# A change to a kernel

A Trainium2 kernel in raw Bass. Each change is traced through the code before it is run; then its result is given, and at the end why.

## The inputs

From the reference program:

~~~python
kernel_name = 'mk_macaron_d1_jaxref_r8_d56d55'
_drawn_inputs = setup_inputs
def setup_inputs(seed: int=0):
    np.random.seed(seed)
    _w = jnp.asarray
    def _L0_attn_setup():
        import jax, jax.numpy as jnp
        import numpy as np
        import math
        N_EMBD = 128
        N_HEAD = 16
        BLOCK_SIZE = 128
        B, T = (4, 128)
        key = jax.random.key(seed)
        ks = jax.random.split(key, 7)
        C = N_EMBD
        return {'x': jax.random.normal(ks[0], (B, T, C), dtype=jnp.float32), 'Wqk': jax.random.normal(ks[1], (C, 2 * C), dtype=jnp.float32) * 0.02, 'bqk': jnp.zeros((2 * C,), dtype=jnp.float32), 'Wgate': jax.random.normal(ks[2], (C, N_HEAD), dtype=jnp.float32) * 0.02, 'bgate': jnp.zeros((N_HEAD,), dtype=jnp.float32), 'Wproj': jax.random.normal(ks[3], (C, C), dtype=jnp.float32) * 0.02, 'bproj': jnp.zeros((C,), dtype=jnp.float32)}
    _L0_attn_in = _L0_attn_setup()
    def _L0_ffn_setup():
        import jax, jax.numpy as jnp
        import numpy as np
        B, T, D, E = (4, 128, 128, 8)
        HD = 4 * D
        key = jax.random.key(seed)
        k1, k2, k3, k4 = jax.random.split(key, 4)
        std = 0.5 * D ** (-0.5)
        bound = 3.0 ** 0.5 * std
        x = jax.random.normal(k1, (B, T, D), dtype=jnp.float32)
        router_w = jax.random.normal(k2, (E, D), dtype=jnp.float32) * 0.02
        expert_fc = jax.random.uniform(k3, (E, D, HD), dtype=jnp.float32, minval=-bound, maxval=bound)
        expert_proj = jax.random.normal(k4, (E, D, HD), dtype=jnp.float32) * 0.02
        return {'x': x, 'router_w': router_w, 'expert_fc': expert_fc, 'expert_proj': expert_proj}
    _L0_ffn_in = _L0_ffn_setup()
    _d = {'L0_attn_x': _L0_attn_in['x'], 'L0_attn_Wqk': _L0_attn_in['Wqk'], 'L0_attn_bqk': _L0_attn_in['bqk'], 'L0_attn_Wgate': _L0_attn_in['Wgate'], 'L0_attn_bgate': _L0_attn_in['bgate'], 'L0_attn_Wproj': _L0_attn_in['Wproj'], 'L0_attn_bproj': _L0_attn_in['bproj'], 'L0_ffn_router_w': _L0_ffn_in['router_w'], 'L0_ffn_expert_fc': _L0_ffn_in['expert_fc'], 'L0_ffn_expert_proj': _L0_ffn_in['expert_proj']}
    _x0 = _d['L0_attn_x']
    _d['L0_attn_x'] = jax.random.normal(jax.random.fold_in(jax.random.key(seed), 1), (8, 512, 128), dtype=_x0.dtype)
    del _x0
    return _d
def setup_inputs(seed=0):
    import zlib
    import numpy as np
    out = dict(_drawn_inputs(seed))
    spreads = {'L0_attn_bqk': (0.0, 0.8), 'L0_attn_bgate': (0.0, 0.8), 'L0_attn_bproj': (0.0, 0.1)}
    factors = {'L0_attn_Wqk': 8.0, 'L0_attn_Wgate': 8.0, 'L0_attn_Wproj': 8.0}
    for name, (base, spread) in spreads.items():
        noise = np.random.default_rng([zlib.crc32(name.encode()), seed]).standard_normal(out[name].shape)
        drawn = base * np.exp(spread * noise) if base else spread * noise
        out[name] = jnp.asarray(drawn.astype(out[name].dtype))
    for name, factor in factors.items():
        out[name] = (out[name] * factor).astype(out[name].dtype)
    return out
~~~

## The kernel

This version passes the check below. Parts that the changes do not touch are left out, as marked.

~~~python
import concourse.bass as bass
from concourse import mybir
from contextlib import ExitStack
B, T, C = 8, 512, 128
N_TILES = B * T // 128
N_HEADS, HEAD = 16, 8
WINDOWS = [max(4, 128 // 2 ** h) for h in range(N_HEADS)]
DENSE = 4
LIGHT = N_HEADS - DENSE
LC = LIGHT * HEAD
SHIFTS = 4
E, HID = 8, 512
KT = HID // 128
SEG = ((slice(0, 12), slice(12, N_TILES)), (slice(0, 20), slice(20, N_TILES)))
SEG_TILES = [[s.stop - s.start for s in segs] for segs in SEG]
MOST = max(max(n) for n in SEG_TILES)
NBS = [[n + E - 1 for n in ns] for ns in SEG_TILES]
BLOCK0 = [(0, n[0]) for n in NBS]
NB = sum(NBS[0])
SCALE = HEAD ** -0.5
# ... lines 21 to 24 left out
HV = HEAD + 1
LQ, DK, LK = 0, LC, LC + DENSE * HV
GL = LK + LC
QKG = GL + N_HEADS
# ... lines 29 to 35 left out
ROW = 2 * C + 1
# ... lines 37 to 54 left out
def macaron(nc, x_in, w_qkg, b_qkg, w_q4, w_k4, b_q4, b_k4, w_proj, b_proj, w_router, w_fc, w_out, consts, out):
# ... lines 56 to 59 left out
    with ctx:
        def sb(name, shape, dt=f32):
            return ctx.enter_context(nc.sbuf_tensor(name, shape, dt))
# ... lines 63 to 66 left out
        xn, x, token = rows[:, :, 0:C], rows[:, :, C:2 * C], rows[:, :, 2 * C]
        late = sb("late", [128, N_TILES * C + 2 * DENSE * 256])
        yg = late[:, 0:N_TILES * C].rearrange("p (n c) -> p n c", c=C)
        P = late[:, N_TILES * C:].rearrange("p (u s k) -> p u s k", u=2, k=128)
        xid = late[:, 0:NB * (C + 1)].rearrange("p (n c) -> p n c", c=C + 1)
        sq = sb("sq", [128, LN_TILES, C])
# ... lines 73 to 77 left out
        wo = sb("wo", [128, E, KT, C])
        wqkg = sb("wqkg", [128, QKG])
        bqkg = sb("bqkg", [128, QKG])
        wq4 = sb("wq4", [128, 128])
        wk4 = sb("wk4", [128, 128])
        bq4 = sb("bq4", [128, DENSE])
        bk4 = sb("bk4", [128, 1])
        wproj = sb("wproj", [128, C])
        bproj = sb("bproj", [128, C])
# ... lines 87 to 101 left out
        before = sb("before", [128, E * MOST])
# ... lines 103 to 115 left out
        xs = sb("xs", [128, 2, C])
# ... lines 117 to 119 left out
        ys = sb("ys", [128, 2, C])
        no_token = hT[:, :, :, :].rearrange("p v k c -> p (v k c)")[:, 0:ROW]
        xb = sb("xb", [128, 4, C])
# ... lines 123 to 126 left out
        qkg = sb("qkg", [128, 2, 4, QKG])
        ks = sb("ks", [128, 2, SHIFTS, 4, LC])
        ks4 = sb("ks4", [128, 2, SHIFTS, 4, HEAD])
        prod = sb("prod", [128, SHIFTS, 4, LC])
        prod4 = sb("prod4", [128, SHIFTS, 4, HEAD])
        part = sb("part", [128, SHIFTS, 4, LC])
        part4 = sb("part4", [128, SHIFTS, 4, HEAD])
# ... lines 134 to 138 left out
        osh = sb("osh", [128, 4, LC])
        o4 = sb("o4", [128, 4 * HEAD])
        nmax = sb("nmax", [128, 4, DENSE])
        PT = sb("PT", [128, 2, SLOTS, 128])
        v_side = sb("v_side", [128, 2, 3, (DENSE - 1) * HV])
# ... lines 144 to 153 left out
        rows_d = nc.dram_tensor("rows_d", [NB * 128, C], f32, kind="Internal")
        late_rows_d = nc.dram_tensor("late_rows_d", [NB * 128, ROW], f32, kind="Internal")
        y_d = nc.dram_tensor("y_d", [NB * 128, C], f32, kind="Internal")
        k_d = nc.dram_tensor("k_d", [PAD + B * T, LC], f32, kind="Internal")
# ... lines 158 to 164 left out
        att_w_s = sem("attention_weights_loaded")
        cleared_s = sem("buffers_cleared")
        ones_s = sem("side_ones_set")
# ... lines 168 to 253 left out
        def normalise_batch(eng, i):
            eng.wait_ge(rstd_s, len(SEG[0]) + 1 + [4 * i < tiles.stop for tiles in LN2].index(True))
            if i:
                eng.wait_ge(a_px_s, i)
            eng.tensor_tensor(xb[:, :, :], xn[:, ds(i * 4, 4), :],
                              rstd[:, ds(i * 4, 4)].unsqueeze(2).to_broadcast([128, 4, C]), ALU.mult).then_inc(xb_s, 1)
        def light_products(eng, i, u):
            lq = qkg[:, u, :, LQ:LQ + LC]
            eng.wait_ge(ks_s[u], (i // 2 + 1) * 32 * SHIFTS)
            if i:
                eng.wait_ge(lsc_s, i)
            eng.tensor_tensor(prod4[:, :, :, :], ks4[:, u, :, :, :],
                              lq[:, :, 0:HEAD].unsqueeze(1).to_broadcast([128, SHIFTS, 4, HEAD]), ALU.mult)
            eng.tensor_tensor(prod[:, :, :, :], ks[:, u, :, :, :],
                              lq.unsqueeze(1).to_broadcast([128, SHIFTS, 4, LC]), ALU.mult).then_inc(lprod_s, 1)
        def light_parts(eng, i, u):
            eng.wait_ge(lp_s, i + 1)
            eng.tensor_tensor(part4[:, :, :, :].rearrange("p s t d -> p (s t) d"),
                              ks4[:, u, :, :, :].rearrange("p s t d -> p (s t) d"),
                              pl4[:, 0:SHIFTS, :, 0].rearrange("p s t -> p (s t)").unsqueeze(2).to_broadcast(
                                  [128, SHIFTS * 4, HEAD]), ALU.mult)
            eng.tensor_tensor(part[:, :, :, :].rearrange("p s t (h d) -> p (s t h) d", d=HEAD),
                              ks[:, u, :, :, :].rearrange("p s t (h d) -> p (s t h) d", d=HEAD),
                              pl4[:, SHIFTS:, :, :].rearrange("p s t h -> p (s t h)").unsqueeze(2).to_broadcast(
                                  [128, SHIFTS * 4 * LIGHT, HEAD]), ALU.mult).then_inc(lpart_s, 1)
        def normalise(eng, f, r, tiles):
            eng.wait_ge(rstd_s, r)
            eng.wait_ge(rt_px_s, GROUPS * f + tiles.stop // RG)
            eng.tensor_tensor(xn[:, tiles, :], xn[:, tiles, :],
                              rstd[:, tiles].unsqueeze(2).to_broadcast([128, len_of(tiles), C]), ALU.mult).then_inc(norm_s, 1)
        @block.sync
        def _(sp):
            for n, tiles in enumerate(LN1):
                sp.dma_start(x[:, tiles, :], x_v[:, tiles, :]).then_inc(x_in_s[n], 16)
                if n == 0:
                    sp.dma_start(cst[:, 0:SOON], consts[:, 0:SOON]).then_inc(const_s, 16)
                    sp.dma_start(wr[:, :], w_router).then_inc(route_w_s, 16)
            sp.dma_start(cst[:, SOON:], consts[:, SOON:]).then_inc(late_const_s, 16)
            sp.wait_ge(cleared_s, 1)
            for k in range(2):
                sp.dma_start(rows_d[k * NP * 128:(k + 1) * NP * 128, :].rearrange("(p n) c -> p n c", p=128),
                             yg[:, 0:NP, :]).then_inc(zero_s, 16)
            sp.dma_start(k_d[0:PAD, :], yg[0:PAD, 0, 0:LC]).then_inc(zero_s, 16)
# ... lines 297 to 305 stand in the diff
                sp.dma_start(xs[:, :, :], src.rearrange("(u p) c -> p u c", p=128)).then_inc(ld_s, 16)
            def load_late(f, k):
                if f:
                    a, b = LATE[k]
                    sp.dma_start(xid[:, a:b, :], late_rows_d[a * 128:b * 128, C:].rearrange("(n p) c -> p n c", p=128)
                                 ).then_inc(xid_s[k], 16)
            def store(f, j, v):
                if f:
                    return
                sp.wait_ge(y_s, 2 * j + v + 1)
                sp.dma_start(y_d[ds(j * 256 + v * 128, 128), :], ys[:, v, :]).then_inc(st_s[v], 16)
            def ffn(f):
                def step(j, first=False, last=False):
                    if not first:
                        store(f, j - 1, 1)
                    if not last:
                        sp.wait_ge(px_s, j + (NP * f + 2))
                        load(f, j + 2)
                    store(f, j, 0)
                sp.wait_ge(scat_s[0], 16 * placed(f, 0))
                load(f, 0)
                load_late(f, 0)
                sp.wait_ge(px_s, NP * f + 1)
                load(f, 1)
                load_late(f, 1)
                step(0, first=True)
                with sp.Fori(1, CROSS[f] - 2) as j:
                    step(j)
                sp.wait_ge(scat_s[1], 16 * placed(f, 1))
                load_late(f, 2)
                with sp.Fori(CROSS[f] - 2, NP - 2) as j:
                    step(j)
                step(NP - 2, last=True)
                step(NP - 1, last=True)
                store(f, NP - 1, 1)
            def keys(i, u):
                sp.wait_ge(qkg_s, 2 * i + 2)
                sp.dma_start(k_d[ds(i * T + PAD, T), :].rearrange("(t p) c -> p t c", p=128),
                             qkg[:, u, :, LK:LK + LC]).then_inc(kw_s, 16)
                sp.wait_ge(kw_s, i * 16 + 16)
                for s in range(SHIFTS):
                    sp.dma_start(ks[:, u, s, :, :],
                                 k_d[ds(i * T + (PAD + s + 1 - SHIFTS), T), :].rearrange("(t p) c -> p t c", p=128)
                                 ).then_inc(ks_s[u], 16)
                for s in range(SHIFTS):
                    sp.dma_start(ks4[:, u, s, :, :],
                                 k_d[ds(i * T + (PAD + s + 1 - 2 * SHIFTS), T), 0:HEAD].rearrange(
                                     "(t p) c -> p t c", p=128)).then_inc(ks_s[u], 16)
                for h in range(1, DENSE):
                    sp.dma_start(v_side[SIDE[h]:SIDE[h] + PREV[h], u, :, (h - 1) * HV:(h - 1) * HV + HEAD],
                                 qkg[128 - PREV[h]:128, u, 0:3, DK + h * HV:DK + h * HV + HEAD]
                                 ).then_inc(v_side_s[u], 16)
            ffn(0)
            sp.wait_ge(zero_s, 48)
            sp.wait_ge(no_row_s, 1)
            for i in range(B):
                keys(i, i % 2)
                a, b = i * FILL, min((i + 1) * FILL, NB)
                if a < b:
                    sp.dma_start(late_rows_d[a * 128:b * 128, :].rearrange("(p n) c -> p n c", p=128),
                                 no_token.unsqueeze(1).to_broadcast([128, b - a, ROW])).then_inc(no_token_s, 16)
            ffn(1)
            sp.wait_ge(out_s, 16 * NB)
        @block.gpsimd
        def _(pool):
            pool.memset(yg[:, 0:NP, :], 0.0).then_inc(cleared_s, 1)
            pool.memset(ones[:, :], 1.0).then_inc(cleared_s, 1)
            pool.memset(P[:, :, :, :], 0.0).then_inc(cleared_s, 1)
            pool.memset(v_side[:, :, :, :], 0.0).then_inc(cleared_s, 1)
            pool.memset(sc[:, :, :, :], -BIG).then_inc(cleared_s, 1)
            pool.wait_ge(cleared_s, 5)
            for h in range(1, DENSE):
# ... lines 378 to 384 stand in the diff
                for t in range(tiles.start, tiles.stop):
                    pool.indirect_dma_start(
                        out=(late_rows_d if f else rows_d)[:, :],
                        out_offset=bass.IndirectOffsetOnAxis(ap=slot[:, t:t + 1].bitcast(u32), axis=0),
                        in_=rows[:, t, :] if f else xn[:, t, :], in_offset=None).then_inc(scat_s[h], 16)
            def put_out(blocks):
                for b in blocks:
                    pool.wait_ge(y_s, 2 * NP + b + 1)
                    pool.indirect_dma_start(
                        out=out_rows, out_offset=bass.IndirectOffsetOnAxis(ap=xid[:, b, C:C + 1].bitcast(u32), axis=0),
                        in_=xid[:, b, 0:C], in_offset=None, bounds_check=B * T - 1, oob_is_err=False).then_inc(out_s, 16)
            def gather(h):
                for v in range(2):
                    pool.wait_ge(st_s[v], 16 * (CROSS[0] + 1 if h == 0 else NP))
                for t in range(SEG[0][h].start, SEG[0][h].stop):
                    pool.indirect_dma_start(
                        out=yg[:, t, :], out_offset=None, in_=y_d[0:(BLOCK0[0][h] + NBS[0][h]) * 128, :],
                        in_offset=bass.IndirectOffsetOnAxis(ap=slot[:, t:t + 1].bitcast(u32), axis=0)
                    ).then_inc(gath_s[t // 4], 16)
            def squares(n, tiles):
                pool.wait_ge(cent_s, n + 1)
                pool.wait_ge(var_s, n)
                pool.tensor_tensor(sq[:, 0:len_of(tiles), :], xn[:, tiles, :], xn[:, tiles, :], ALU.mult).then_inc(sq_s, 1)
            def centre(tiles):
                pool.wait_ge(mean_s, 1)
                pool.tensor_tensor(xn[:, tiles, :], x[:, tiles, :],
# ... lines 411 to 417 stand in the diff
            def window(i):
                if i > 0:
                    light_products(pool, i, i % 2)
                if i + 2 < B:
                    normalise_batch(pool, i + 2)
                if i == 1:
                    centre(LN2[2])
                    squares(6, LN2[2])
                if 3 <= i < 7:
                    normalise(pool, 1, len(SEG[0]) + len(LN2) + 1 + i - 3, batch(i - 3))
                if i == 2:
                    add_output_bias(6, slice(LN2[1].start, N_TILES))
                if i + 1 < B:
                    light_parts(pool, i, i % 2)
            pool.wait_ge(zero_s, 48)
            scatter(0, 0, SEG[0][0], 1)
            scatter(0, 1, SEG[0][1], 2)
            gather(0)
            squares(4, LN2[0])
            normalise_batch(pool, 0)
            gather(1)
            add_output_bias(4, LN2[0])
            for i in range(B):
                window(i)
            pool.wait_ge(no_token_s, 16 * -(-NB // FILL))
            scatter(1, 0, slice(0, 16), 6)
            scatter(1, 0, batch(4), 7)
            put_out(range(0, EARLY_OUT))
            normalise(pool, 1, len(SEG[0]) + len(LN2) + 6, SEG[1][1])
            scatter(1, 1, SEG[1][1], 8)
            put_out(range(EARLY_OUT, NB))
        @block.scalar
        def _(act):
            act.preload_act_table(ACT.Exp)
            def squares(n, tiles, at=0):
                act.wait_ge(cent_s, n + 1)
                if at == 0 and n:
                    act.wait_ge(var_s, n)
                act.activation(sq[:, at:at + len_of(tiles), :], xn[:, tiles, :], ACT.Square).then_inc(sq_s, 1)
            def square_sums(n, tiles):
                act.wait_ge(cent_s, n + 1)
                act.wait_ge(var_s, n)
# ... lines 460 to 527 left out
            def copy_keys(i):
                act.wait_ge(k_s, i + 1)
                act.activation(kT[:, i % 2, :], bank[6][:, :], ACT.Identity, bias=bk4[:, 0:1]).then_inc(qkT_s, 1)
# ... lines 531 to 553 left out
                act.activation(pl[:, :], scm[:, :], ACT.Exp, scale=SCALE).then_inc(lp_s, 1)
            def gates(i):
                act.wait_ge(gl_s, i + 1)
                act.activation(ge[:, i % 2, :, :], gl[:, :, :], ACT.Exp).then_inc(ge_s, 1)
            def copy_gated(i):
                act.wait_ge(gp_s, i + 1)
                act.activation(gT, bank[6][:, :], ACT.Copy).then_inc(gT_s, 1)
            def slot_of(i, n):
                nxt = ahead(i, n, 1)
                if nxt:
                    dense_probs(*nxt)
                copy_probs(i, n)
                if i + 1 < B:
                    if n == 0:
                        copy_batch(i + 1)
                    if n in (1, 2):
                        copy_queries(i + 1, (2 * n - 2, 2 * n - 1))
                    if n == 3:
                        copy_keys(i + 1)
                    if n == 6:
                        gates(i + 1)
                if n == (5 if i + 1 < B else 4):
                    light_probs(i)
                if n == 4 and i:
                    copy_gated(i - 1)
                if (i, n) == (0, 4):
                    squares(5, LN2[1])
                if i >= 2 and n == (1 if 2 < i < B - 1 else 3 if i == 2 else 5):
                    (squares if i + 1 < B else square_sums)(7 + i - 2, batch(i - 2))
                at = 5 if i + 1 == B else 1
                if i >= 2 and n in (at, at + 1):
                    route_copy(1, 2 * (i - 2) + n - at, (2, 2))
            squares(0, LN1[0])
            squares(1, LN1[1], at=LN1[0].stop)
            for g in range(GROUPS):
                for n in (2, 3):
                    if RG * g == LN1[n].start:
                        squares(n, LN1[n])
                route_copy(0, g, (6, 7))
            act.wait_ge(late_const_s, 16)
            act.activation(identb[:, :], ident, ACT.Copy).then_inc(masks_s, 1)
            a, b_ = CONST_AT["mask_first"][0], CONST_AT["mask_rest"][1]
            act.activation(maskb[:, :], cst[:, a:b_], ACT.Copy).then_inc(masks_s, 1)
# ... lines 597 to 603 stand in the diff
            copy_queries(0, range(DENSE))
            copy_keys(0)
            gates(0)
            dense_probs(0, 0)
            for i in range(B):
                for n in range(UNITS):
                    slot_of(i, n)
            copy_gated(B - 1)
            route_copy(1, 12, (2, 4))
            route_copy(1, 13, (2, 4))
            act.wait_ge(slot_s, 3)
            ffn(1, {0: [lambda: square_sums(13, batch(B - 2))], 1: [lambda: square_sums(14, batch(B - 1))],
                    CROSS[1] - 2: [lambda: act.wait_ge(slot_s, 4)]},
                before=[lambda: route_copy(1, 14, (2, 4)), lambda: route_copy(1, 15, (2, 4))])
        @block.vector
        def _(dve):
            steps = [0]
            def step(ins):
                steps[0] += 1
                ins.then_inc(step_s, 1)
                dve.wait_ge(step_s, steps[0])
            def row_sums(tiles):
                step(nc.vector.tensor_reduce(rowsum[:, tiles], x[:, tiles, :], AX.X, ALU.add))
            def means(tiles):
                nc.vector.tensor_scalar(rowsum[:, tiles], rowsum[:, tiles], -1.0 / C, None, ALU.mult).then_inc(mean_s, 1)
            def over_c(a, tiles):
                return a[:, tiles].unsqueeze(2).to_broadcast([128, tiles.stop - tiles.start, C])
            def centre(tiles, more=False):
                ins = nc.vector.scalar_tensor_tensor(xn[:, tiles, :], over_c(rowsum, tiles), -1.0 / C,
                                                     x[:, tiles, :], ALU.mult, ALU.add)
                if not more:
                    ins.then_inc(cent_s, 1)
            def sum_squares(n, tiles, at, more=False):
                dve.wait_ge(sq_s, n + 1)
                ins = nc.vector.tensor_reduce(var[:, tiles], sq[:, at:at + len_of(tiles), :], AX.X, ALU.add)
                if not more:
                    ins.then_inc(var_s, 1)
            def variance(n, tiles):
                sum_squares(n, tiles, 0)
            def root_guess(n, tiles):
                dve.wait_ge(var_s, n + 1)
                step(nc.vector.tensor_scalar(var[:, tiles], var[:, tiles], 1.0 / C, EPS, ALU.mult, ALU.add))
                step(nc.vector.tensor_scalar(rstd[:, tiles].bitcast(i32), var[:, tiles].bitcast(i32),
                                             -0.5, float(0x5f3759df), ALU.mult, ALU.add))
            def root_step(tiles, last=False):
# ... lines 649 to 652 left out
                if last:
# ... lines 654 to 656 left out
            def spread(n, tiles):
                root_guess(n, tiles)
                for k in range(3):
                    root_step(tiles, last=k == 2)
            def choose(f, h, b):
                k = SEG_TILES[f][h]
                logits = bank[b][:, 512 - k * E:].rearrange("p (t e) -> p t e", e=E)
                def along(ap):
                    return ap.unsqueeze(2).to_broadcast([128, k, E])
# ... lines 666 to 668 left out
                step(nc.vector.tensor_tensor(tied[:, 0:k, :], tied[:, 0:k, :],
                                             const("first_of_ties").unsqueeze(1).to_broadcast([128, k, E]), ALU.mult))
# ... lines 671 to 675 left out
            def count_blocks(f, h, b):
# ... lines 677 to 684 left out
                step(nc.vector.tensor_tensor(by_expert(over, k), n_tok[:, :].unsqueeze(2).to_broadcast([128, E, k]),
                                             const("full_blocks")[:, 0:k].unsqueeze(1).to_broadcast([128, E, k]), ALU.is_gt))
                step(nc.vector.tensor_reduce(n_blk[:, :], by_expert(over, k), AX.X, ALU.add))
                step(nc.vector.tensor_tensor_scan(blk_end[:, :], ones[:, 0:E], n_blk[:, :], 0.0, ALU.mult, ALU.add))
            def place_blocks(f, h):
# ... lines 690 to 693 left out
                step(nc.vector.tensor_tensor(past[:, 0:blocks, :],
                                             const("block_no")[0:1, 0:blocks].unsqueeze(2).to_broadcast([1, blocks, E]),
                                             blk_end[0:1, :].unsqueeze(1).to_broadcast([1, blocks, E]), ALU.is_ge))
                step(nc.vector.tensor_reduce(expert_f[:, 0:blocks], past[:, 0:blocks, :], AX.X, ALU.add))
                step(nc.vector.tensor_scalar(expert[:, b0:b0 + blocks], expert_f[:, 0:blocks], float(E - 1), None, ALU.min))
            def place_tokens(f, h, b):
                k = SEG_TILES[f][h]
                ranks = bank[b][:, 0:k * E].rearrange("p (t e) -> p t e", e=E)
                step(nc.vector.tensor_tensor(by_expert(place, k), by_expert(before, k),
                                             base[:, :].unsqueeze(2).to_broadcast([128, E, k]), ALU.add))
# ... lines 704 to 713 left out
            def copy_out(f, j, v, fresh=False):
                dve.wait_ge(py_s, 2 * j + (2 * NP * f + v + 1))
                made = bank[OUT_BANK[f] + v][:, 0:128]
                if f:
                    rest = xid[:, ds(2 * j + v, 1), 0:C]
# ... lines 719 to 748 left out
            def add_bias(i, k):
                dve.wait_ge(qkg_p_s, 2 * i + k + 1)
                nc.vector.tensor_tensor(qkg[:, i % 2, 2 * k:2 * k + 2, :],
                                        bank[5][:, 0:2 * QKG].rearrange("p (t c) -> p t c", t=2),
                                        bqkg[:, :].unsqueeze(1).to_broadcast([128, 2, QKG]), ALU.add).then_inc(qkg_s, 1)
# ... lines 754 to 764 left out
            def light_sums(i):
# ... lines 766 to 768 left out
                step(nc.vector.tensor_reduce(sc[:, SHIFTS:, :, :].rearrange("p s t h -> p (s t) h"),
                                             prod[:, :, :, :].rearrange("p s t (h d) -> p (s t) h d", d=HEAD),
# ... lines 771 to 773 left out
            def light_scores(i):
# ... lines 775 to 777 left out
                nc.vector.tensor_tensor(scm_s, sc_s, lmax[:, :].unsqueeze(1).to_broadcast([128, 8, 4 * LIGHT]),
                                        ALU.subtract).then_inc(lsc_s, 1)
            def gate_logits(i):
# ... lines 781 to 785 left out
                nc.vector.tensor_tensor(gl[:, :, :], g, gmax[:, :].unsqueeze(2).to_broadcast([128, 4, N_HEADS]),
                                        ALU.subtract).then_inc(gl_s, 1)
            def over_d(a):
                return a.unsqueeze(a.ndim).to_broadcast(list(a.shape) + [HEAD])
            def light_outputs(i):
# ... lines 791 to 795 left out
                step(nc.vector.tensor_tensor(osh[:, :, 0:HEAD], osh[:, :, 0:HEAD],
                                             o4[:, :].rearrange("p (t d) -> p t d", d=HEAD), ALU.add))
            def gate(i):
# ... lines 799 to 801 left out
                nc.vector.tensor_tensor(dg[:, :, DENSE:], den[:, :, :], gsum[:, :].unsqueeze(2).to_broadcast([128, 4, LIGHT]), ALU.mult)
                dve.wait_ge(pv_s, 4 * i + 4)
                dense = bank[4][:, 0:4 * DENSE * HV].rearrange("p (t h d) -> p t h d", t=4, d=HV)
                step(nc.vector.tensor_tensor(dg[:, :, 0:DENSE], dense[:, :, :, HEAD],
                                             gsum[:, :].unsqueeze(2).to_broadcast([128, 4, DENSE]), ALU.mult))
# ... lines 807 to 810 left out
                nc.vector.tensor_tensor(gated[:, :, DENSE * HEAD:].rearrange("p t (h d) -> p t h d", d=HEAD),
                                        osh[:, :, :].rearrange("p t (h d) -> p t h d", d=HEAD),
                                        over_d(fac[:, :, DENSE:]), ALU.mult)
                nc.vector.tensor_tensor(gated[:, :, 0:DENSE * HEAD].rearrange("p t (h d) -> p t h d", d=HEAD),
                                        dense[:, :, :, 0:HEAD],
# ... lines 816 to 823 left out
            besides = {
                (0, 2): lambda: light_products(nc.vector, 0, 0),
                (0, 0): lambda: residual(LN2[1], 4), (0, 1): lambda: row_sums(LN2[1]), (0, 3): lambda: centre(LN2[1]),
                (0, 5): lambda: variance(5, LN2[1]), (0, 6): lambda: spread(5, LN2[1]),
                (1, 1): lambda: residual(LN2[2], 5), (1, 2): lambda: (row_sums(LN2[2]), means(LN2[2])),
                (2, 1): lambda: variance(6, LN2[2]), (2, 4): lambda: spread(6, LN2[2]),
                (6, 4): lambda: choose(1, 0, 2),
                (6, 6): lambda: (count_blocks(1, 0, 2), place_blocks(1, 0)),
                (7, 1): lambda: place_tokens(1, 0, 2),
                (B - 1, 5): lambda: (light_parts(nc.vector, B - 1, (B - 1) % 2), light_outputs(B - 1)),
            }
            def slot_of(i, n):
                nxt = ahead(i, n, 2)
                if nxt:
                    dense_max(*nxt)
                if i >= 2 and n == (0 if i + 1 < B else 4):
                    half_attended(i - 1)
                    row_sums(batch(i - 2))
                    if i == 2:
                        dve.wait_ge(cent_s, len(LN1) + len(LN2))
                    centre(batch(i - 2))
                if i:
                    if n == 0:
                        light_outputs(i - 1)
                    if n == 1:
                        gate(i - 1)
                    if n == 6:
                        attended(i - 1)
                early = i + 1 == B
                if n == 3 - early:
                    light_sums(i)
                if i + 1 < B:
                    if n in (2, 4):
                        add_bias(i + 1, n // 2 - 1)
                    if n == 5:
                        gate_logits(i + 1)
                if n == 4 - early:
                    light_scores(i)
                if i >= 2:
                    if n == (4 if i == 2 else 2) and i + 1 < B:
                        variance(7 + i - 2, batch(i - 2))
                    if n == (6 if i == 2 else 5) and i < 6:
                        spread(7 + i - 2, batch(i - 2))
                if (i, n) in besides:
                    besides[i, n]()
            dve.wait_ge(const_s, 16)
            dve.wait_ge(cleared_s, 5)
            dve.wait_ge(x_in_s[0], 16)
            row_sums(LN1[0])
            centre(LN1[0])
            dve.wait_ge(x_in_s[1], 16)
            row_sums(LN1[1])
            centre(LN1[1])
            dve.wait_ge(x_in_s[2], 16)
            row_sums(LN1[2])
            centre(LN1[2])
            sum_squares(0, LN1[0], 0)
            sum_squares(1, LN1[1], LN1[0].stop)
            spread(1, SEG[0][0])
            choose(0, 0, 4)
            dve.wait_ge(x_in_s[3], 16)
            row_sums(LN1[3])
            centre(LN1[3])
            normalise(nc.vector, 0, 1, SEG[0][0])
            count_blocks(0, 0, 4)
            place_blocks(0, 0)
            place_tokens(0, 0, 4)
            variance(2, LN1[2])
            variance(3, LN1[3])
            spread(3, SEG[0][1])
            choose(0, 1, 3)
            normalise(nc.vector, 0, 2, SEG[0][1])
            count_blocks(0, 1, 3)
            place_blocks(0, 1)
            place_tokens(0, 1, 3)
            def add_early(i):
                return lambda: residual(batch(i), i + 1)
            def sum_early(i):
                return lambda: row_sums(batch(i))
            def centre_early(i):
                return lambda: centre(batch(i), more=i < 2)
            def squares_early(i):
                return lambda: sum_squares(4, batch(i), 4 * i, more=i < 2)
            def root_early(last=False):
                return lambda: root_step(LN2[0], last)
            ffn(0, {NP - 8: ([add_early(0)], [add_early(1)]),
                    NP - 7: ([add_early(2)], [sum_early(0)]),
                    NP - 6: ([sum_early(1)], [sum_early(2)]),
                    NP - 5: ([centre_early(0)], [centre_early(1)]),
                    NP - 4: ([centre_early(2)], ()),
                    NP - 3: ((), [squares_early(0)]),
                    NP - 2: ([squares_early(1)], [squares_early(2)]),
# ... lines 916 to 922 stand in the diff
            add_bias(0, 1)
            gate_logits(0)
            dense_max(0, 0)
            dense_max(0, 1)
            for i in range(B):
                for n in range(UNITS):
                    slot_of(i, n)
            last = SEG[1][1]
            spread(11, batch(4))
            normalise(nc.vector, 1, len(SEG[0]) + len(LN2) + 5, batch(4))
            gate(B - 1)
            half_attended(B - 1)
            row_sums(batch(B - 2))
            centre(batch(B - 2))
            attended(B - 1)
            half_attended(B)
            row_sums(batch(B - 1))
            centre(batch(B - 1))
            def late_loaded(k):
                return lambda: dve.wait_ge(xid_s[k], 16)
            def root_late(last_step=False):
                return lambda: root_step(last, last_step)
            choose(1, 1, 2)
            ffn(1, {0: ([late_loaded(0)], ()),
                    1: ((), [lambda: root_guess(14, last), root_late()]),
                    2: ([root_late()], [root_late(True)]),
                    3: ([lambda: count_blocks(1, 1, 2)], [lambda: place_blocks(1, 1)]),
                    LATE[1][0] // 2: ([late_loaded(1), lambda: place_tokens(1, 1, 2)], ()),
                    CROSS[1]: ([late_loaded(2)], ())})
        @block.tensor
        def _(pe):
            def route_turn(f, g, banks):
                m = GROUPS * f + g
                if f == 0:
                    pe.wait_ge(cent_s, 1 + [RG * g < tiles.stop for tiles in LN1].index(True))
                else:
                    pe.wait_ge(cent_s, len(LN1) + len(LN2) + 1 + RG * g // 4)
                if f == 1 and RG * g == SEG[1][1].start:
                    pe.wait_ge(slot_s, 3)
                if m > 1:
                    pe.wait_ge(rt_T_s, m - (banks[0] != banks[1]))
                for k in range(RG):
                    mm = pe.transpose(bank[banks[g % 2]][:, k * 128:(k + 1) * 128], xn[:, RG * g + k, :], ident)
# ... lines 966 to 1000 left out
            def ffn_step(f, j, first=False, last=False):
# ... lines 1002 to 1006 left out
                if not last:
# ... lines 1008 to 1010 left out
            def ffn(f, work):
# ... lines 1012 to 1024 left out
                ffn_step(f, NP - 1, last=True)
# ... lines 1026 to 1033 left out
            def dense_queries(i):
# ... lines 1035 to 1037 left out
                pe.matmul(bank[7][:, :], wq4[:, :], xnT[:, i % 2, :], start=True, stop=True).then_inc(q_s, 1)
            def dense_keys(i):
                pe.matmul(bank[6][:, :], wk4[:, :], xnT[:, i % 2, :], start=True, stop=True).then_inc(k_s, 1)
            def project_tiles(i, k):
                if 2 * i + k:
                    pe.wait_ge(qkg_s, 2 * i + k)
                for v in range(2):
                    t = 2 * k + v
                    mm = pe.matmul(bank[5][:, v * QKG:(v + 1) * QKG], xnT[:, i % 2, t * 128:(t + 1) * 128], wqkg[:, :],
# ... lines 1047 to 1070 left out
            def outputs(i, t):
# ... lines 1072 to 1077 left out
                v = lambda tile, h: qkg[:, u, tile, DK + h * HV:DK + (h + 1) * HV]
                o = lambda h, to: bank[4][:, (t * DENSE + h) * HV:(t * DENSE + to) * HV]
# ... lines 1080 to 1090 left out
                pe.wait_ge(qkT_s, (DENSE + 1) * min(i + 3, B))
                for t in range(4):
                    mm = pe.transpose(bank[6][:, t * 128:(t + 1) * 128], gated[:, t, :], ident)
                mm.then_inc(gp_s, 1)
            def project(i):
                pe.wait_ge(gT_s, i + 1)
                for t in range(4):
                    mm = pe.matmul(bank[7][:, t * 128:(t + 1) * 128], gT[:, t * 128:(t + 1) * 128], wproj[:, :],
                                   start=True, stop=True)
                mm.then_inc(proj_s, 1)
            def slot_of(i, n):
                nxt = ahead(i, n, 2)
                if nxt:
                    scores(*nxt)
                if n == 0 and i:
                    outputs(i - 1, 3)
                if n == 3:
                    outputs(i, 0)
                    outputs(i, 1)
                if n == 5:
                    outputs(i, 2)
                turn_probs(i, n)
                if i + 1 < B:
                    if n == 0:
                        turn_batch(i + 1)
                    if n == 1:
                        dense_queries(i + 1)
                        project_tiles(i + 1, 0)
                    if n == 2:
                        dense_keys(i + 1)
                    if n == 3:
                        project_tiles(i + 1, 1)
                if i:
                    if n == 4:
                        turn_gated(i - 1)
                    if n == 5:
                        project(i - 1)
                if i >= 2:
                    g, at = 2 * (i - 2), 5 if i + 1 == B else 1
                    if n in (at + 1, at + 2):
                        route_logits(1, g + n - at - 1, 2)
                    if n in (at, at + 1):
                        route_turn(1, g + n - at, (2, 2))
                if (i, n) == (6, 5):
                    rank(1, 0, 2)
            pe.wait_ge(const_s, 16)
            pe.wait_ge(cleared_s, 5)
            pe.wait_ge(route_w_s, 16)
            route_turn(0, 0, (6, 7))
            for g in range(GROUPS):
                if g + 1 < GROUPS:
                    route_turn(0, g + 1, (6, 7))
                route_logits(0, g, 4 if RG * g < SEG[0][0].stop else 3)
                if g == 8:
# ... lines 1145 to 1153 stand in the diff
            for k in range(2):
                project_tiles(0, k)
            scores(0, 0)
            scores(0, 1)
            pe.wait_ge(y_s, 2 * NP)
            for i in range(B):
                for n in range(UNITS):
                    slot_of(i, n)
            route_logits(1, 11, 2)
            outputs(B - 1, 3)
            turn_gated(B - 1)
            project(B - 1)
            def last_added():
                pe.wait_ge(att_s, B)
            for pair in ((12, 13), (14, 15)):
                for g in pair:
                    route_turn(1, g, (2, 4))
                for g in pair:
                    route_logits(1, g, 2)
            last_added()
            ffn(1, {1: [lambda: rank(1, 1, 2)]})
def kernel(**inputs):
    import numpy as np
    import concourse.bacc as bacc
    from concourse import mybir as mb
    from concourse.bass_utils import run_bass_kernel_spmd as run
    a = {k.split("_", 1)[1]: np.ascontiguousarray(v) for k, v in inputs.items()}
    wqk, bqk = a["attn_Wqk"], a["attn_bqk"]
# ... lines 1182 to 1190 stand in the diff
    off = [np.where((lag >= 0) & (lag < w), 0.0, -BIG) for w in WINDOWS[:DENSE]]
    o = np.arange(7, -1, -1)
    light = np.where(p[:, None, None] < o[None, :, None], -BIG, np.zeros((128, 8, LIGHT)))
    consts = {
        "ident": np.eye(128), "below": np.triu(np.ones((128, 128)), 1),
        "mask_first": np.concatenate([m[:, 128:] for m in off], axis=1),
        "mask_rest": np.concatenate([m[:, 128 - v:] for m, v in zip(off, PREV)], axis=1),
        "light_mask": light.reshape(128, -1),
        "first_of_ties": np.tile(np.arange(E, 0, -1), (128, 1)),
        "block_no": np.tile(np.arange(max(max(n) for n in NBS)), (128, 1)),
        "full_blocks": np.tile(128 * np.arange(MOST), (128, 1)),
        "token": p[:, None] + 128 * np.arange(N_TILES)[None, :],
        "head_scale": SCALE * (p[:, None] // 32 == np.arange(DENSE)[None, :]),
    }
    consts = np.concatenate([consts[n] for n in CONST], axis=1).astype(np.float32)
    no_bias = np.zeros(HEAD, bqk.dtype)
    b_q4 = np.concatenate([spread_heads(np.concatenate([bqk[h * HEAD:(h + 1) * HEAD] if g == h else no_bias
                                                        for g in range(DENSE)])[None, :]).reshape(128, 1)
# ... lines 1209 to 1218 stand in the diff
        "w_router": a["ffn_router_w"].T, "w_fc": a["ffn_expert_fc"],
        "w_out": a["ffn_expert_proj"].transpose(0, 2, 1), "consts": consts,
    }
    arrays = {k: np.ascontiguousarray(v) for k, v in arrays.items()}
    nc = bacc.Bacc("TRN2", target_bir_lowering=False, num_devices=1)
    args = [nc.dram_tensor(f"in_{n}", v.shape, mb.dt.from_np(v.dtype), kind="ExternalInput").ap() for n, v in arrays.items()]
    out = nc.dram_tensor("out_rows", (B, T, C), mb.dt.float32, kind="ExternalOutput").ap()
    macaron(nc, *args, out)
    r = run(nc, [{f"in_{n}": v for n, v in arrays.items()}], core_ids=[0])
    return r.results[0]["out_rows"]
~~~

## The check

Each version is built for the chip and then run in the instruction-level simulator with its race detector on. The run must end, and the outputs must be finite and agree with the reference within bounds. A version can fail by a data race, a semaphore race, a deadlock, NaN or inf, wrong values, a read of memory that it has not written, or a refusal by the build. The simulator fills memory that was never written with NaN and refuses most reads of bytes that still belong to an earlier tile.

## Change 1, to the kernel above

~~~diff
--- before.py
+++ after.py
@@ -297,9 +297,13 @@
             sp.dma_start(fc[:, :, :], w_fc.rearrange("e d h -> d e h")).then_inc(ffn_w_s, 16)
             sp.dma_start(wo[:, :, :, :].rearrange("p e k d -> p (e k) d"),
                          w_out.rearrange("e (k p) d -> p (e k) d", p=128)).then_inc(ffn_w_s, 16)
-            for dst, src in ((wqkg, w_qkg), (wq4, w_q4), (wk4, w_k4), (bq4, b_q4), (bk4, b_k4), (wproj, w_proj)):
+            for dst, src in ((wqkg, w_qkg), (bqkg, b_qkg.to_broadcast([128, QKG - DENSE]))):
+                sp.dma_start(dst[:, 0:DK], src[:, 0:DK]).then_inc(att_w_s, 16)
+                sp.dma_start(dst[:, DK:LK].rearrange("p (h d) -> p h d", d=HV)[:, :, 0:HEAD],
+                             src[:, LC:LC + DENSE * HEAD].rearrange("p (h d) -> p h d", d=HEAD)).then_inc(att_w_s, 16)
+                sp.dma_start(dst[:, LK:QKG], src[:, LC + DENSE * HEAD:QKG - DENSE]).then_inc(att_w_s, 16)
+            for dst, src in ((wq4, w_q4), (wk4, w_k4), (bq4, b_q4), (bk4, b_k4), (wproj, w_proj)):
                 sp.dma_start(dst[:, :], src).then_inc(att_w_s, 16)
-            sp.dma_start(bqkg[:, :], b_qkg.to_broadcast([128, QKG])).then_inc(att_w_s, 16)
             sp.dma_start(bproj[:, :], b_proj.to_broadcast([128, C])).then_inc(att_w_s, 16)
             def load(f, j):
                 src = late_rows_d[ds(j * 256, 256), 0:C] if f else rows_d[ds(j * 256, 256), :]
@@ -378,7 +382,9 @@
                 if h > 1:
                     pool.wait_ge(ones_s, h - 1)
                 pool.memset(v_side[SIDE[h]:SIDE[h] + PREV[h], :, :, h * HV - 1:h * HV], 1.0).then_inc(ones_s, 1)
-            pool.wait_ge(ones_s, DENSE - 1)
+            for w, last in ((wqkg, 0.0), (bqkg, 1.0)):
+                pool.memset(w[:, DK:LK].rearrange("p (h d) -> p h d", d=HV)[:, :, HEAD:HV], last).then_inc(ones_s, 1)
+            pool.wait_ge(ones_s, DENSE + 1)
             def scatter(f, h, tiles, steps):
                 pool.wait_ge(norm_s, steps)
                 pool.wait_ge(slot_s, 2 * f + h + 1)
@@ -411,7 +417,7 @@
                                    rowsum[:, tiles].unsqueeze(2).to_broadcast([128, len_of(tiles), C]), ALU.add
                                    ).then_inc(cent_s, 1)
             def add_output_bias(n, tiles):
-                pool.wait_ge(att_w_s, 16 * 8)
+                pool.wait_ge(att_w_s, 16 * 12)
                 pool.wait_ge(cent_s, n + 1)
                 pool.tensor_tensor(x[:, tiles, :], x[:, tiles, :],
                                    bproj[:, :].unsqueeze(1).to_broadcast([128, len_of(tiles), C]), ALU.add).then_inc(bias_s, 1)
@@ -597,7 +603,7 @@
             act.wait_ge(slot_s, 1)
             act.wait_ge(ffn_w_s, 32)
             ffn(0, {CROSS[0] - 2: [lambda: act.wait_ge(slot_s, 2)]})
-            act.wait_ge(att_w_s, 16 * 8)
+            act.wait_ge(att_w_s, 16 * 12)
             act.activation(bq4s[:, :], bq4[:, :], ACT.Copy, scale=SCALE).then_inc(bq_s, 1)
             copy_batch(0)
             act.wait_ge(bq_s, 1)
@@ -916,7 +922,7 @@
                     NP - 1: ([lambda: root_guess(4, LN2[0]), root_early()], [root_early(), root_early(last=True)])})
             nc.vector.memset(no_token, NO_TOKEN).then_inc(no_row_s, 1)
             nc.vector.tensor_copy(token.bitcast(i32), const("token"))
-            dve.wait_ge(att_w_s, 16 * 8)
+            dve.wait_ge(att_w_s, 16 * 12)
             dve.wait_ge(late_const_s, 16)
             add_bias(0, 0)
             normalise_batch(nc.vector, 1)
@@ -1145,9 +1151,9 @@
                     rank(0, 0, 4)
             rank(0, 1, 3)
             ffn(0, {})
-            pe.wait_ge(att_w_s, 16 * 8)
+            pe.wait_ge(att_w_s, 16 * 12)
             pe.wait_ge(masks_s, 2)
-            pe.wait_ge(ones_s, DENSE - 1)
+            pe.wait_ge(ones_s, DENSE + 1)
             turn_batch(0)
             dense_queries(0)
             dense_keys(0)
@@ -1182,9 +1188,6 @@
     def spread_heads(w):
         z = np.zeros((w.shape[0], 32 - HEAD), w.dtype)
         return np.concatenate([p for h in range(DENSE) for p in (w[:, h * HEAD:(h + 1) * HEAD], z)], axis=1)
-    def with_ones(w, last):
-        column = np.full((w.shape[0], 1), last, w.dtype)
-        return np.concatenate([p for h in range(DENSE) for p in (w[:, h * HEAD:(h + 1) * HEAD], column)], axis=1)
     p = np.arange(128)
     key = np.arange(-128, 128)
     lag = p[:, None] - key[None, :]
@@ -1209,10 +1212,8 @@
                            for h in range(DENSE)], axis=1)
     arrays = {
         "x": a["attn_x"],
-        "w_qkg": np.concatenate([wqk[:, DENSE * HEAD:C], with_ones(wqk[:, C:C + DENSE * HEAD], 0.0), wqk[:, C + DENSE * HEAD:],
-                                 a["attn_Wgate"]], axis=1),
-        "b_qkg": np.concatenate([bqk[None, DENSE * HEAD:C], with_ones(bqk[None, C:C + DENSE * HEAD], 1.0),
-                                 bqk[None, C + DENSE * HEAD:], a["attn_bgate"][None, :]], axis=1),
+        "w_qkg": np.concatenate([wqk[:, DENSE * HEAD:], a["attn_Wgate"]], axis=1),
+        "b_qkg": np.concatenate([bqk[DENSE * HEAD:], a["attn_bgate"]])[None, :],
         "w_q4": spread_heads(wqk[:, :C]), "w_k4": spread_heads(wqk[:, C:]),
         "b_q4": b_q4, "b_k4": spread_heads(bqk[None, C:]).reshape(128, 1),
         "w_proj": a["attn_Wproj"], "b_proj": a["attn_bproj"][None, :],
~~~

### Trace

1. Hunks in order.
- SP loads: `wqkg` and `bqkg` each load in three DMAs (columns `0:DK`, the 8-wide parts of `DK:LK`, `LK:QKG`). Five plain loads and `bproj` follow, all on `att_w_s`.
- Pool: two new memsets on column `HEAD:HV` of each dense group (0.0 in `wqkg`, 1.0 in `bqkg`), each incrementing `ones_s`. The wait becomes `DENSE + 1`.
- Pool, ACT, DVE, PE: the `att_w_s` wait goes from `16 * 8` to `16 * 12`.
- PE: the `ones_s` wait goes from `DENSE - 1` to `DENSE + 1`.
- Host: `with_ones` is removed, and `w_qkg` and `b_qkg` lose the four padding columns.

2. Constants. `LIGHT` = 12, `LC` = 96, `HV` = 9, `DK` = 96, `LK` = 96 + 36 = 132, `GL` = 228, `QKG` = 244. The new host width is `wqk[:, 32:]` = 224 columns plus 16 gate columns = 240 = `QKG - DENSE`. `b_qkg` is [1, 240], and it broadcasts to [128, 240].

3. Does each source range land where the old layout put it?
- `src[:, 0:96]` is `wqk[:, 32:128]`, the old first part, into `dst[:, 0:96]`.
- `src[:, 96:128]` is `wqk[:, 128:160]` = `wqk[:, C:C + 32]`, the dense keys. It is viewed [128, 4, 8] and goes into `dst[:, 96:132]` viewed [128, 4, 9], cut to `0:8`. Head 0 fills 96..103, head 1 fills 105..112, head 3 fills 123..130.
- `src[:, 128:240]` is `wqk[:, 160:256]` plus 16 gate columns, 112 wide, into `dst[:, 132:244]`, 112 wide.
- The memsets fill columns 104, 113, 122 and 131, with 0.0 for the weights and 1.0 for the bias, the values `with_ones` supplied.

The columns written total 96 + 32 + 4 + 112 = 244, so both tiles are fully written with the old contents.

4. Do the memsets race with the DMAs? Nothing orders Pool's memsets against SP's loads. The DMA ranges are 0..95, 96..103, 105..112, 114..121, 123..130 and 132..243. The memset columns are 104, 113, 122 and 131. No element is named by both. The Trainium skill, page "DMA: Bandwidth & Descriptors", lists that below 512 B a transfer does a read-modify-write, and these runs are 32 B (byte offset 384 + 36h). It does not say that neighbouring SBUF bytes are rewritten. A comparable layout exists in `keys`, where 8-wide DMA runs into `v_side` sit beside a memset ones column, though that memset finishes long before. On the printed access patterns the byte sets are disjoint, so this pair has no conflicting access. The remaining risk is a detector that compares bounding ranges, which no printed line shows.

5. Count on `att_w_s`. Before the change it was 6 + 1 + 1 = 8 DMAs, matching `16 * 8`. After it is 2 × 3 = 6, plus 5, plus `bproj` = 12 DMAs, total 192 = `16 * 12`. All four printed waits (Pool, ACT, DVE, PE) ask for 192, the full count. No partial value is waited on, so no mix of early completions can meet it. Waits inside omitted lines cannot be seen; the diff alters four waits, one per consuming engine.

6. Count on `ones_s`. The loop runs h = 1, 2, 3. Trip h = 1 has no wait and increments. Trip h = 2 waits ≥ 1, and at that point only one incrementing instruction has been issued. Trip h = 3 waits ≥ 2 with two issued. Then come the two new memsets, and `wait_ge(ones_s, 5)`. The total is 3 + 2 = 5 = `DENSE + 1`.

7. Can a wait be met by different increments? The old `wait_ge(ones_s, 3)` between the h = 3 memset and later work is gone, so three memsets are in flight with no waits among them. The waits at 1 and 2 sit on Pool itself and pass before those three are issued. Both remaining waits, Pool's and PE's, are at 5, which needs all five increments. No printed line waits at 3 or 4. The removed wait is replaced by the stronger one at the same place in Pool's stream, ahead of `pool.wait_ge(zero_s, 48)`.

8. Neighbours on Pool. The h = 3 memset writes `v_side`, the next writes `wqkg`, and the next writes `bqkg`. These are three tensors and none is read by these instructions, so the lack of ordering between Q7 cores does not touch them.

9. PE reads `wqkg[:, :]` in `project_tiles`. Before `project_tiles(0, k)` stand `pe.wait_ge(att_w_s, 16 * 12)` and `pe.wait_ge(ones_s, DENSE + 1)`. Both writers, DMA and memset, are awaited directly.

10. DVE reads `bqkg[:, :]` in `add_bias`, including column 104 from Pool's memset. DVE waits on `att_w_s` but has no printed wait on `ones_s`. `dve.wait_ge(cleared_s, 5)` comes too early to cover it. Is the read unordered? `add_bias(0, 0)` begins with `dve.wait_ge(qkg_p_s, 2 * i + k + 1)` = 1. It reads `bank[5]`, which `project_tiles` writes, and this wait is its only printed guard for that bank. The increment is in omitted lines 1047 onward, the tail of `project_tiles`. PE issues those matmuls after `pe.wait_ge(ones_s, 5)`, so the chain is memset complete, `ones_s` = 5, PE matmul, `qkg_p_s`, DVE read. A second chain is fully printed. Pool passes `wait_ge(ones_s, 5)` and later runs `squares(4, LN2[0])`, which increments `sq_s`. DVE's `squares_early` calls `sum_squares(4, ...)`, which waits `sq_s >= 5` inside `ffn(0, ...)`, ahead of `add_bias(0, 0)`. That line orders the memset before the read.

11. Deadlock? The new memsets wait on nothing, and the DMAs follow `sp.wait_ge(cleared_s, 1)` as before. Both totals are reachable without any consumer acting first.

12. Legality. The memsets target SBUF, fp32, shape [128, 4, 1] with partition in dim 0 and a step of 9 elements, which GpSimd may write. The DMAs are same-dtype copies on SP with partition outermost and a contiguous last dimension. The middle DMA has 128 × 4 runs over 16 engines, 32 each, far under 65,535. The bias source repeats along dim 0, and the same DMA page allows a source to repeat. Slicing after `to_broadcast` and splitting the free dimension leaves the partition step at 0. No SBUF is added.

13. Weighing. Column mapping, both semaphore totals and both readers check out, and no fault certain on any schedule was found. The riskiest new access is DVE's read of the ones columns of `bqkg`, closed by `pool.wait_ge(ones_s, DENSE + 1)` through `sq_s`, and by PE's wait through `qkg_p_s`. Next is the unordered but disjoint memset and DMA pair of step 4, which would show as a race only under coarse range tracking. The version is expected to pass.

Verdict before the run: it passes the check (chance of passing: 85 in 100).

### Result

The version failed with a data race.

~~~text
RaceCondition: Serialization hazard (Pool instruction with Q7 core 0 writing SBUF partitions 32-47 then Pool instruction with Q7 core 2 writing SBUF partitions 32-47): the earlier instruction is Pool instruction #12 and engine Pool is only synchronized with Pool instructions through #11 when the current instruction issues; two Q7 cores both reading, or both writing, the same 16 SBUF partitions at the same time can corrupt data and hang the Pool engine (seen on trn2 hardware). Make the Pool engine wait for the earlier instruction's completion before it issues the current one.
Earlier instruction:
I-367 :  PL Memset wait:S[side_ones_set]>=2 out=[dt.float32@v_side_set+5210:[[162, 16], [27, 6]]] mode=Const constant=1065353216  update:S[side_ones_set]++1
Current instruction:
I-368 :  PL Memset out=[dt.float32@wqkg_set+104:[[244, 128], [9, 4]]] mode=Const constant=0  update:S[side_ones_set]++1
~~~

## Trying a fix

The message pairs two Pool memsets. The earlier, #12, has offset 5210 = 32 * 162 + 26 with 16 partitions. That is `v_side` from partition 32, column `3 * HV - 1`, so h = 3; core 0 writes 32-47. The current one covers 128 partitions of `wqkg` from partition 0, so core 2 writes 32-47. The h = 3 memset waits only for `ones_s` at 2, which covers the memset before it. Change 1 moved the wait that covered it behind both new memsets. Step 8 cleared the pair because the tensors differ, but this hazard goes by partitions and cores. The repair has to await the third increment before the `wqkg` memset. The two new memsets both span 128 partitions from 0, so each core keeps its own 16 and no wait is owed between them.

~~~diff
--- before.py
+++ after.py
@@ -383,4 +383,5 @@
                     pool.wait_ge(ones_s, h - 1)
                 pool.memset(v_side[SIDE[h]:SIDE[h] + PREV[h], :, :, h * HV - 1:h * HV], 1.0).then_inc(ones_s, 1)
+            pool.wait_ge(ones_s, DENSE - 1)
             for w, last in ((wqkg, 0.0), (bqkg, 1.0)):
                 pool.memset(w[:, DK:LK].rearrange("p (h d) -> p h d", d=HV)[:, :, HEAD:HV], last).then_inc(ones_s, 1)
~~~

The wait at 3 needs all three `v_side` increments, and the two later increments are issued on Pool behind it, so they cannot race with it. The total stays 5 for the Pool and PE waits, and no deadlock arises. The failure may have hidden a conflict between the new memsets and the unordered DMAs into `wqkg` and `bqkg`. Their bytes are disjoint, so only coarse range tracking would report it. That leaves a modest risk. Chance of passing: 88 in 100.

The patched version passed the check.

The run confirms that awaiting the third `ones_s` increment before the `wqkg` memset removes the reported pair. It also shows that the detector accepts the unordered, byte-disjoint memset and DMA pair; the patched version was not run on a chip. The patch cures the fault. It gives up only the overlap of the h = 3 memset with the two new ones, and keeps all of the change. No other printed place needs the mend.

## Why change 1 failed

The deciding rule comes from the message: two Q7 cores that both read, or both write, the same 16 partitions at the same time conflict; here the two writes go to different tensors. The Trainium skill, page "GPSIMD Engine Reference", says that consecutive Pool instructions are no barrier between cores. In the passing kernel `pool.wait_ge(ones_s, DENSE - 1)` stood directly behind the last `v_side` memset, so every later Pool instruction was issued after that memset had completed.

The message reports corruption and hangs on trn2 hardware; a chip was not run.

The trace in hindsight. Step 8 looked at the right neighbours and closed them wrongly: "These are three tensors and none is read by these instructions, so the lack of ordering between Q7 cores does not touch them." It assumed that only shared bytes or a read matter, and never compared the partition ranges.

The loop has `pool.wait_ge(ones_s, h - 1)` between memsets whose columns (8, 17, 26) are disjoint, while the five memsets on `cleared_s` run with no wait among them. The waits in the loop protect no shared bytes of these writes.

Step 7 called the wait "replaced by the stronger one at the same place"; it now stood behind two new memsets, so it no longer separated the h = 3 memset from its successor. Step 10 called its second chain "fully printed", but the body of DVE's `ffn`, which runs `squares_early`, is in left-out lines. The counts in steps 2, 3, 5 and 6 hold. The unordered memset and DMA pair of step 4 remains in the patched version.

To carry over. When a Pool instruction is added next to one that covers an offset partition range such as `v_side[SIDE[h]:SIDE[h] + PREV[h], ...]`, compare the partition ranges of the two, not just their tensors, and count the Q7 cores from each operand's start partition. Where two different cores would both read, or both write, the same 16 partitions, check that a completion wait still stands between the two instructions. A wait whose count is raised but which now sits behind the new instructions does not separate that pair.
